# A change to a kernel

A Trainium2 kernel in raw Bass. Each change is traced through the code before it is run; then its result is given, and at the end why.

## The inputs

From the reference program:

~~~python
kernel_name = 'mk_decoder_postln_d2_seqx_r4_e1c7a7'
~~~

The reference program's inputs, by name, type and shape:

~~~text
x: float32 [8, 256, 256]
ctx_1024: float32 [8, 120, 256]
mask_BxSxS2_ik0: int32 [8, 256, 120]
L0_attn_W_Q: float32 [16, 64, 256]
L0_attn_W_K: float32 [16, 64, 256]
L0_attn_W_V: float32 [16, 64, 256]
L0_attn_W_O: float32 [16, 256, 64]
L0_xattn_W: float32 [256, 256]
L0_xattn_b: float32 [256]
L0_ffn_gate_w: float32 [256, 8]
L0_ffn_dense_1_w: float32 [8, 1024, 256]
L0_ffn_dense_1_b: float32 [8, 1024]
L0_ffn_dense_2_w: float32 [8, 256, 512]
L0_ffn_dense_2_b: float32 [8, 256]
L1_attn_Wq: float32 [256, 256]
L1_attn_Wk: float32 [256, 256]
L1_attn_Wv: float32 [256, 256]
L1_attn_gate_w: float32 [256, 256]
L1_attn_gate_b: float32 [256]
L1_attn_p_w: float32 [256, 256]
L1_attn_p_b: float32 [256]
L1_attn_out_w: float32 [256, 256]
L1_attn_out_b: float32 [256]
L1_attn_clock_w: float32 [256, 16]
L1_attn_clock_b: float32 [16]
L1_attn_ln1_g: float32 [256]
L1_attn_ln1_b: float32 [256]
L1_attn_ln2_g: float32 [256]
L1_attn_ln2_b: float32 [256]
L1_attn_mlp_w1: float32 [256, 1024]
L1_attn_mlp_b1: float32 [1024]
L1_attn_mlp_w2: float32 [1024, 256]
L1_attn_mlp_b2: float32 [256]
L1_xattn_Wq: float32 [256, 256]
L1_xattn_Wk: float32 [256, 256]
L1_xattn_Wv: float32 [256, 256]
L1_xattn_Wp: float32 [256, 256]
L1_xattn_bp: float32 [256]
L1_ffn_W_r: float32 [256, 256]
L1_ffn_W_k: float32 [256, 256]
L1_ffn_W_v: float32 [256, 256]
L1_ffn_mu_r: float32 [256]
L1_ffn_mu_k: float32 [256]
~~~

## The kernel

This version passes the check below. Parts that the changes do not touch are left out, as marked.

~~~python
import concourse.bass as bass
from concourse import mybir
from contextlib import ExitStack
import numpy as np
F32 = mybir.dt.float32
I32 = mybir.dt.int32
U32 = mybir.dt.uint32
ALU = mybir.AluOpType
ACT = mybir.ActivationFunctionType
AX = mybir.AxisListType
B, S, D = 8, 256, 256
S2 = 120
P = 128
KD = D // P
GB = 2
G = B // GB
GT = GB * S
NT = GT // P
TILES = B * S // P
# ... lines 20 to 23 left out
NE, FF = 8, 512
FC = FF // P
W1, W2 = KD * 2 * FF, FC * D
# ... lines 27 to 32 stand in the diff
HX, DHX = 4, 64
CAUSAL = P + S
CONTEXT = 40672
AHEAD_ROWS = 3
class Memory:
    WORDS = 48 * 1024
    def __init__(self, nc, ctx):
        self.words = ctx.enter_context(nc.sbuf_tensor("words", [P, self.WORDS], F32))
        self.psum = ctx.enter_context(nc.psum_tensor("bank", [P, 8 * 512], F32))
        self.bank = [self.psum[:, i * 512:(i + 1) * 512] for i in range(8)]
        self.mark, self.limit = 0, self.WORDS
# ... lines 44 to 46 left out
    def sem(self, name):
        s = self.free.pop() if self.free else self.ctx.enter_context(self.nc.semaphore(name))
        self.used.append(s)
        return s
    def take(self, shape, dt=F32):
        n = int(np.prod(shape[1:]))
        assert self.mark + n <= self.limit, (shape, self.mark)
        v = cut(self.words, self.mark, shape[1:], shape[0])
        self.mark += n + n % 2
        return v if dt == F32 else v.bitcast(dt)
# ... lines 57 to 110 left out
def load_expert(sp, dram, keep, e):
# ... lines 112 to 117 left out
    sp.dma_start(b2[:, e * D:(e + 1) * D], dram["b2"][e:e + 1, :].to_broadcast([P, D])).then_inc(done, 16)
def attention_layers(nc, dram, memory, keep):
    with ExitStack() as ctx:
        sb = memory.take
        bank = memory.bank
        sem = memory.sem
        w1, w2, b1, b2 = keep["experts"]
        ident = keep["ident"]
# ... lines 126 to 138 left out
        memory.mark = max(memory.mark, keep["behind"])
# ... lines 140 to 149 left out
        maski, maskf = sb([P, NT, S2], I32), sb([P, NT, S2])
        qx = sb([P, KD, GT])
        probx, probxt = sb([P, NT, S2]), sb([S2, NT, P])
        negx, sumx, invx = (sb([P, NT]) for _ in range(3))
        x2t = sb([P, KD, GT])
        fifth = x2t[:, :, :].rearrange("p k n -> p (k n)")[:, 0:2 * CAUSAL].rearrange("p (n c) -> p n c", n=2)
        score8, top8 = sb([P, NT, NE]), sb([P, NT, 8])
# ... lines 157 to 163 stand in the diff
        length, end, spare = sb([P, NE]), sb([P, NE]), sb([P, NE])
# ... lines 165 to 171 stand in the diff
        weights, xloaded, loaded, const, rowsout = (sem(f"a_{n}") for n in ("weights", "xloaded", "loaded", "const", "rowsout"))
        chunk, ev_act, ev_dve = sem("chunk"), sem("ev_act"), sem("ev_dve")
# ... lines 174 to 176 left out
        xlogit, xshift, xexp, xtp, xtc = (sem(n) for n in ("xlogit", "xshift", "xexp", "xtp", "xtc"))
        gmm, gread, gdiff, gexp = sem("gmm"), sem("gread"), sem("gdiff"), sem("gexp")
        tables, chosen, counted, ranked = sem("tables"), sem("chosen"), sem("counted"), sem("ranked")
        hotlow, hothigh, lasthigh, placed, gathered, selected, sourced = (sem(n) for n in (
            "hotlow", "hothigh", "lasthigh", "placed", "tabled", "selected", "sourced"))
        n1, n2 = Norm(memory, "n1"), Norm(memory, "n2")
        filled, restqueries, routed = sem("a_filled"), sem("a_restqueries"), sem("routed")
# ... lines 184 to 223 left out
        def hot(n):
            quarter = OH // 2
            if n < quarter:
                return firsthots[:, n, :, :]
            if n < 3 * quarter:
                return weighthots[:, n - quarter, :, :]
            if n < 4 * quarter:
                return tokenhots[:, n - 3 * quarter, :, :]
            if n < 6 * quarter:
                return latehots[:, n - 4 * quarter, :, :]
            return (firsthots if n < 7 * quarter else tokenhots)[:, n % quarter, :, :]
# ... lines 235 to 239 left out
        def _(sp):
            def load_x(g):
                sp.dma_start(xt[:, :, :], dram["xt"].rearrange("(k p) n -> p k n", p=P)[:, :, bass.ts(g, GT)]).then_inc(xloaded, 16)
            def load_rest(g):
# ... lines 244 to 246 left out
                sp.dma_start(memt[:, :, :, :].rearrange("p k b s -> p k (b s)"),
                             dram["ctxt"].rearrange("(k p) n -> p k n", p=P)[:, :, bass.ts(g, GB * S2)]).then_inc(loaded, 16)
# ... lines 249 to 257 left out
            for g in range(G):
# ... lines 259 to 261 left out
                else:
                    sp.wait_ge(zcopied, UNITS * G)
                    sp.dma_start(b1[:, :, :], dram["b1"].rearrange("p (e c) -> p e c", e=NE)).then_inc(keep["b1load"], 16)
# ... lines 265 to 279 left out
        def _(pool):
# ... lines 281 to 285 left out
            pool.affine_select(out=ident[:, :], in_=ident[:, :], compare_op=ALU.not_equal, fill=1.0, base=0,
                               pattern=[[-1, P]], channel_multiplier=1)
            for c in (0, S):
                pool.affine_select(out=mask0[:, c:c + P], in_=mask0[:, c:c + P], compare_op=ALU.is_ge,
                                   fill=-1e10, base=0, pattern=[[-1, P]], channel_multiplier=1)
            pool.drain()
# ... lines 292 to 299 stand in the diff
            pool.affine_select(out=earlier[:, :], in_=earlier[:, :], compare_op=ALU.is_ge, fill=0.0, base=-1,
                               pattern=[[1, P]], channel_multiplier=-1)
            pool.drain()
            pool.nop().then_inc(tables, 1)
            def one_hot(n, both_parts=True):
                r, t = n % 2, n // 2
                if n >= 3 * OH:
# ... lines 307 to 313 stand in the diff
                pool.wait_ge(n.stats, FINAL + b + 1)
# ... lines 315 to 354 left out
            pool.wait_ge(routed, 1)
            pool.wait_ge(rowsout, 16 * NT * G)
            for j in range(AHEAD_ROWS):
                pool.indirect_dma_start(keep["e_rows"][:, j, :], None, dram["x2"][:, :],
                                        bass.IndirectOffsetOnAxis(ap=keep["source"][:, j:j + 1], axis=0)).then_inc(keep["gathered"][j], 16)
        @block.tensor
        def _(pe):
# ... lines 362 to 641 left out
        def _(act):
# ... lines 643 to 645 left out
            def exponentials(g, i):
                act.wait_ge(shifted, UNITS * g + i + 1)
                for n in range(2):
                    for t in range(2):
                        c = slice(t * P, t * P + P * (t + 1))
                        last = act.activation(weights_of(i)[:, n, c], weights_of(i)[:, n, c], ACT.Exp,
                                              bias=negmax[:, i % SLOTS0, n, t:t + 1], scale=-1.0,
# ... lines 653 to 665 left out
            def last_rows(n, b, source, out):
                act.wait_ge(n.turned, NT * FINAL + b + 1)
                act.activation(out[:, :, batch(b)], both_of(source), ACT.Copy).then_inc(n.copied, 1)
            def last_queries(b):
                act.wait_ge(xmm, KD * FINAL + b + 1)
                act.activation(qx[:, 0, batch(b)], both_of(QUERIED[b])[:, 0, :], ACT.Identity, bias=bx[:, 0:1])
                act.activation(qx[:, 1, batch(b)], both_of(QUERIED[b])[:, 1, :], ACT.Identity, bias=bx[:, 1:2]).then_inc(lastqueries, 1)
# ... lines 673 to 681 left out
            def last_gate(b):
                act.wait_ge(gdiff, FINAL + b + 1)
                act.wait_ge(n2.rstd, FINAL + b + 1)
                for t in tiles_of(b):
                    last = act.activation(ge[:, t:t + 1], gd[:, t:t + 1], ACT.Exp, scale=n2.inv[:, t:t + 1])
                last.then_inc(gexp, 1)
            def last_hots(b):
                hots = range(3 * OH + OH // 2 * b, 3 * OH + OH // 2 * (b + 1))
                act.wait_ge(ranked, FINAL + b + 1)
                for n in hots:
                    r, t = n % 2, n // 2
                    act.wait_ge(placed, free_after(n))
# ... lines 694 to 702 stand in the diff
            for g in range(G):
                for p in range(TURNS):
# ... lines 705 to 718 left out
                for c in range(AHEAD, NCH + 1):
                    if c == TURN1:
                        rows_copy(g, n1, (2, 3), x1t)
                    if c == QUERIES:
                        act.wait_ge(xmm, KD * g + 1)
                        act.activation(qx[:, 0, :], bank[4][:, :], ACT.Identity, bias=bx[:, 0:1]).then_inc(qxr, 1)
# ... lines 725 to 754 left out
        def _(dve):
# ... lines 756 to 758 left out
            def masked_max(g, i):
# ... lines 760 to 762 left out
                for n in range(2):
                    for t in range(2):
                        c = slice(t * P, t * P + P * (t + 1))
                        last = dve.tensor_tensor_reduce(out=weights_of(i)[:, n, c], in0=bank[SCORES[i % 2][n]][:, c], in1=mask0[:, c],
                                                        scale=-DH0 ** -0.5, scalar=3e38, op0=ALU.add, op1=ALU.min,
# ... lines 768 to 775 left out
            def choose(g, b=None):
                own = slice(0, NT) if b is None else slice(HALF0 * b, HALF0 * b + HALF0)
                tiles = slice(NT * g + own.start, NT * g + own.stop)
# ... lines 779 to 791 stand in the diff
                last.then_inc(chosen, 1)
            def rank(g, b=None):
                own = slice(0, NT) if b is None else slice(HALF0 * b, HALF0 * b + HALF0)
# ... lines 795 to 801 stand in the diff
                dve.tensor_reduce(place, picked[:, :, own, :], AX.X, ALU.add)
                dve.drain()
                dve.tensor_scalar(high[:, :, own], place, -(P - 1) / 2, 1 / P, ALU.add, ALU.mult)
                dve.drain()
                dve.tensor_scalar(high[:, :, own], high[:, :, own], ROUND, -ROUND, ALU.add, ALU.add)
                dve.drain()
                dve.scalar_tensor_tensor(low[:, :, tiles], high[:, :, own], -float(P), place, ALU.mult, ALU.add)
                dve.scalar_tensor_tensor(code[:, :, tiles], at, float(REGION), high[:, :, own], ALU.mult, ALU.add)
                dve.drain()
                dve.nop().then_inc(ranked, 1)
            def columns():
                dve.tensor_scalar(length[:, :], bank[SUMMED[1]][:, HALF0 * NE:HALF0 * NE + NE], (P - 1) / 2, 1 / P, ALU.add, ALU.mult)
                dve.drain()
                dve.tensor_scalar(length[:, :], length[:, :], ROUND, -ROUND, ALU.add, ALU.add)
                dve.drain()
# ... lines 817 to 823 stand in the diff
                dve.tensor_reduce(owner[:, :], passed[:, :, :], AX.X, ALU.add)
                dve.drain()
                dve.tensor_copy(keep["owner"][:, :], owner[:, :])
                dve.tensor_tensor(passed[:, :, :], passed[:, :, :], spare[:, 0:NE - 1].unsqueeze(1).to_broadcast([P, SLOT_TILES, NE - 1]), ALU.mult)
                dve.drain()
                dve.tensor_reduce(column[:, :], passed[:, :, :], AX.X, ALU.add)
                dve.drain()
                dve.tensor_tensor(column[:, :], column[:, :], number[:, :], ALU.add)
                dve.drain()
                dve.tensor_scalar(passed[:, :, 0], column[:, :], index[:, 0:1], None, ALU.is_equal).then_inc(selected, 1)
# ... lines 834 to 846 left out
            def last_rows(n, b, out):
                dve.drain()
                dve.wait_ge(n.rstd, FINAL + b + 1)
                for t in tiles_of(b):
                    dve.tensor_scalar(out(t), n.y[:, t, :], n.mv[:, t, 0:1], n.inv[:, t:t + 1],
                                      ALU.subtract, ALU.mult).then_inc(n.normed, 1)
            def last_max(b):
                dve.drain()
                dve.wait_ge(lastlogits, b + 1)
                for i, t in enumerate(tiles_of(b)):
                    dve.tensor_tensor_reduce(out=probx[:, t, :], in0=bank[HEADS[b]][:, i * S2:(i + 1) * S2], in1=maskf[:, t, :],
                                             scale=-1.0, scalar=3e38, op0=ALU.add, op1=ALU.min, accum_out=negx[:, t:t + 1]).then_inc(xshift, 1)
# ... lines 859 to 870 left out
            def last_gate(b):
# ... lines 872 to 880 left out
                dve.tensor_tensor(gd[:, h], top8[:, h, 1], top8[:, h, 0], ALU.subtract).then_inc(gdiff, 1)
                dve.drain()
                dve.tensor_copy(keep["at"][:, NT * FINAL + HALF0 * b:NT * FINAL + HALF0 * b + HALF0, :], at8[:, h, 0:2])
            def last_shares(b):
                h, tiles = slice(HALF0 * b, HALF0 * b + HALF0), slice(NT * FINAL + HALF0 * b, NT * FINAL + HALF0 * b + HALF0)
# ... lines 886 to 896 left out
            for g in range(G):
# ... lines 898 to 920 left out
                for c in range(AHEAD, NCH + 1):
# ... lines 922 to 933 left out
                    if c == LOGITS:
                        dve.drain()
                        for t in range(NT):
                            dve.wait_ge(xlogit, NT * g + t + 1)
                            dve.tensor_tensor_reduce(out=probx[:, t, :], in0=bank[6 + t % 2][:, 0:S2], in1=maskf[:, t, :],
                                                     scale=-1.0, scalar=3e38, op0=ALU.add, op1=ALU.min, accum_out=negx[:, t:t + 1]).then_inc(xshift, 1)
# ... lines 940 to 949 left out
                    if c == GATE:
                        dve.wait_ge(gmm, g + 1)
                        dve.tensor_copy(score8[:, :, :], bank[2][:, 0:NT * NE].rearrange("p (t e) -> p t e", t=NT)).then_inc(gread, 1)
# ... lines 953 to 958 left out
                        dve.tensor_tensor(gd[:, :], top8[:, :, 1], top8[:, :, 0], ALU.subtract).then_inc(gdiff, 1)
                        dve.drain()
                        dve.tensor_copy(keep["at"][:, NT * g:NT * (g + 1), :], at8[:, :, 0:2])
# ... lines 962 to 985 left out
            rank(FINAL, 0)
# ... lines 987 to 990 left out
            rank(FINAL, 1)
            columns()
# ... lines 993 to 999 stand in the diff
    with ExitStack() as ctx:
        sb = memory.take
        bank = memory.bank
        sem = memory.sem
# ... lines 1004 to 1011 stand in the diff
        gate, value, sig = (sb([P, FF]) for _ in range(3))
        hidden, wfix = sb([P, 2, FF]), sb([P, 2, W1])
# ... lines 1014 to 1021 stand in the diff
        BANKG, BANKV, BANKY, BANKR = (0, 1), (2, 3), (4, 5), (6, 7)
        block = ctx.enter_context(nc.Block(no_gpsimd_drain=True))
        @block.sync
        def _(sp):
            for e in range(NE):
                sp.wait_ge(expload[e % EARLY], 48 * (e // EARLY + 1))
                sp.sem_inc(ready, 1)
                if e == 0:
                    sp.wait_ge(gathered[0], 16)
                    sp.wait_ge(gathered[1], 16)
# ... lines 1032 to 1036 left out
            sp.dma_start(keep["l_brow"][:, :, :], dram["rows"].rearrange("(o r) n -> o r n", o=1).to_broadcast([P, 3, D])).then_inc(keep["rows"], 16)
# ... lines 1038 to 1042 left out
        def _(pool):
            def gather(j):
                pool.indirect_dma_start(rows[:, j % AHEAD_ROWS, :], None, dram["x2"][:, :],
                                        bass.IndirectOffsetOnAxis(ap=source[:, j:j + 1], axis=0)).then_inc(gathered[j % AHEAD_ROWS], 16)
            def copy_values(j):
# ... lines 1048 to 1051 left out
                elif j == ARRIVING:
                    pool.wait_ge(ready, NE)
                if j >= 2:
                    pool.wait_ge(upvalue, j - 1)
                pool.tensor_copy(halves(wfix[:, j % 2, :], 1), halves(w1[:, bass.ds(e * W1, W1)], 1)).then_inc(vcopied, 1)
# ... lines 1057 to 1060 left out
            for j in range(SLOT_TILES):
                if j + 2 < SLOT_TILES:
                    if j + AHEAD_ROWS < SLOT_TILES:
# ... lines 1064 to 1077 stand in the diff
                pe.wait_ge(gathered[j % AHEAD_ROWS], 16 * (j // AHEAD_ROWS) + 16)
                for k in range(KD):
                    last = pe.transpose(bank[BANKR[j % 2]][:, k * P:(k + 1) * P], rows[:, j % AHEAD_ROWS, k * P:(k + 1) * P], ident[:, :])
                last.then_inc(rturned, 1)
            def owner_of(j):
                return pe.value_load(owneri[0:1, j:j + 1], min_val=0, max_val=NE - 1)
            def up(j, half):
# ... lines 1085 to 1094 left out
                last.then_inc((upgate, upvalue)[half], 1)
            def down_product(j, e):
                pe.wait_ge(hready, j + 1)
                if j >= 2:
                    pe.wait_ge(yread, j - 1)
# ... lines 1100 to 1120 left out
        def _(act):
# ... lines 1122 to 1124 left out
            def sigmoid(j):
                act.wait_ge(clipped, j + 1)
                act.activation(sig[:, :], gate[:, :], ACT.Sigmoid, scale=1.702).then_inc(gated, 1)
            def copy_weights(j):
# ... lines 1129 to 1132 left out
                elif j == ARRIVING:
                    act.wait_ge(ready, NE)
                if j >= 2:
                    act.wait_ge(upgate, j - 1)
                act.activation(halves(wfix[:, j % 2, :], 0), halves(w1[:, bass.ds(e * W1, W1)], 0), ACT.Copy).then_inc(wcopied, 1)
# ... lines 1138 to 1142 left out
            for j in range(SLOT_TILES):
                if j + 2 < SLOT_TILES:
                    copy_weights(j + 2)
                if j + 1 < SLOT_TILES:
# ... lines 1147 to 1166 stand in the diff
                s = j % 2
                dve.drain()
                dve.wait_ge(upgate, j + 1)
                for c in range(FC):
                    last = dve.tensor_scalar(gate[:, c * P:(c + 1) * P], bank[BANKG[s]][:, c * P:(c + 1) * P],
                                             bias[:, bass.ds(e * 2 * FC + c, 1)], 9.0, ALU.add, ALU.min)
                last.then_inc(clipped, 1)
                dve.wait_ge(upvalue, j + 1)
# ... lines 1175 to 1182 stand in the diff
                    dve.wait_ge(ystored[j % 2], 16 * (j // 2))
                dve.wait_ge(down, j + 1)
                dve.tensor_tensor(y[:, j % 2, :], bank[BANKY[j % 2]][:, 0:D], b2[:, bass.ds(e * D, D)], ALU.add).then_inc(yread, 1)
            e = owner_of(0)
            step(0, e)
            for j in range(SLOT_TILES):
                if j + 1 < SLOT_TILES:
                    following = owner_of(j + 1)
                    step(j + 1, following)
                result(j, e)
                e = following
def last_layers(nc, dram, memory, keep):
    with ExitStack() as ctx:
        sb = memory.take
        bank = memory.bank
        psum = memory.psum
        sem = memory.sem
# ... lines 1200 to 1207 left out
        ident = keep["ident"]
# ... lines 1209 to 1214 left out
        pmax, rden = sb([P, KD * GB]), sb([P, NT, H1])
# ... lines 1216 to 1222 stand in the diff
        n5, n6, n7 = (Norm(memory, n, keep["x"]) for n in ("n5", "n6", "n7"))
        n8, n9 = Norm(memory, "n8", keep["x"], turned=False), Norm(memory, "n9", keep["x"], product=False, turned=False)
        rows_in = keep["l_rows_in"]
# ... lines 1226 to 1250 left out
        lastsm, lastpxt = cut(heads, 0, (NT, HX * S2)), cut(heads, 1920, (NT, HX * P), S2)
# ... lines 1252 to 1258 stand in the diff
        ssready, rnr, turning, swung, roped = (sem(n) for n in ("ssready", "rnr", "turning", "swung", "roped"))
# ... lines 1260 to 1264 left out
        apart, mixed, kmm, relu, kact, rmm, rsig = (sem("l_" + n) for n in ("apart", "mixed", "kmm", "relu", "kact", "rmm", "rsig"))
# ... lines 1266 to 1292 left out
        def returned(g, n):
            return early_rows[n // NT][:, n % NT * D:n % NT * D + D] if g == 1 else back[:, n, :]
# ... lines 1295 to 1299 left out
        def both(n, b):
# ... lines 1301 to 1321 left out
        def _(sp):
# ... lines 1323 to 1339 stand in the diff
            def store(g):
# ... lines 1341 to 1343 left out
            for p in range(PERIODS):
# ... lines 1345 to 1347 left out
                if p == 0:
                    sp.dma_start(memt[:, :, :], dram["ctxt"].rearrange("(k p) n -> p k n", p=P)[:, :, bass.ts(LAST, GB * S2)]).then_inc(loaded, 16)
# ... lines 1350 to 1357 stand in the diff
                sp.wait_ge(n9.normed, t + 1)
                sp.dma_start(dram["out"].rearrange("(i p) n -> i p n", p=P)[NT * LAST + t], x(LAST, t)).then_inc(stored, 16)
# ... lines 1360 to 1377 stand in the diff
                pool.memset(mask1[:, :], 3e38)
# ... lines 1379 to 1388 left out
                pool.affine_select(out=maskx[:, :], in_=maskx[:, :], compare_op=ALU.is_ge, fill=-8e13, base=0,
                                   pattern=[[-1, S2]], channel_multiplier=1)
                pool.drain()
                pool.nop().then_inc(const, 1)
            def add_rest(g):
                pool.tensor_tensor(keep["x"][:, bass.ts(g, NT), :], keep["x"][:, bass.ts(g, NT), :], x1[:, :, :], ALU.add).then_inc(biased1, 1)
# ... lines 1395 to 1403 left out
                pool.tensor_tensor(powers[:, 2:4, h], powers[:, 0:2, h], minus_half[:, 2:4, h], ALU.pow).then_inc(n3.rstd, 1)
# ... lines 1405 to 1411 stand in the diff
                part = slice(HALF * D * b, HALF * D * b + HALF * D)
                pool.tensor_tensor(early_rows[0][:, part], early_rows[0][:, part], early_rows[1][:, part], ALU.add)
                own = keep["x"][:, NT + HALF * b:NT + HALF * b + HALF, :].rearrange("p t d -> p (t d)")
                pool.drain()
                pool.tensor_tensor(own, own, early_rows[0][:, part], ALU.add).then_inc(combined, 1)
# ... lines 1417 to 1423 left out
            for b in range(GB):
                pool.wait_ge(uready, b + 1)
                pool.tensor_tensor(csum[:, :, batch(b)], csum[:, :, batch(b)], clog[:, :, batch(b)], ALU.add).then_inc(clogged, 1)
                for t in range(NT)[rows_of(b)]:
                    if b:
                        scaled_rows(t - HALF)
                    pool.wait_ge(turning, t + 1)
# ... lines 1431 to 1438 stand in the diff
            pool.memset(x5t[:, :, :, 0:1], 0.0)
            for p in range(1, PERIODS):
# ... lines 1441 to 1462 left out
                if z is not None:
                    rstd(z, n7, 1)
                    pool.wait_ge(n7.copied, 2 * z + 2)
# ... lines 1466 to 1474 stand in the diff
                        pool.wait_ge(s1m, PAIRS1 * a + 2 * q + 2)
# ... lines 1476 to 1500 left out
            def older_norm(b):
                rstd(OTHER, n8, b)
                pool.drain()
                for t in range(HALF * b, HALF * b + HALF):
                    pool.tensor_scalar(x(OTHER, t), x(OTHER, t), n8.mv[:, t, 0:1], n8.inv[:, t:t + 1], ALU.subtract, ALU.mult).then_inc(n8.normed, 1)
# ... lines 1506 to 1514 left out
            pool.tensor_tensor(rl[:, :, :].rearrange("p k (b s) -> p (k b) s", b=GB), columns[:, :, 1:S + 1], columns[:, :, 0:S],
                               ALU.subtract).then_inc(apart, 1)
# ... lines 1517 to 1528 left out
        def _(pe):
# ... lines 1530 to 2029 left out
        def _(act):
# ... lines 2031 to 2035 left out
            def affine_copy(g, n, b, src, dst, gain, bias):
                act.wait_ge(n.turned, 2 * g + b + 1)
                for k in range(KD):
                    last = act.activation(half(dst, b)[:, k, :, :], turned_rows(src)[:, k, :, :], ACT.Identity,
                                          bias=cols[:, bias, k:k + 1], scale=cols[:, gain, k:k + 1])
                last.then_inc(n.copied, 1)
            def rectified(g, i, positive, size):
                c = FORMS[i]
                bias = cols[:, (BP, BCLK, BGATE)[c // 2], c % 2:c % 2 + 1]
# ... lines 2045 to 2047 left out
            def gelu(g, c):
                act.wait_ge(m1mm, MC * g + c + 1)
                source = FIRSTM1[c] if g == 0 else M1BANK[c % 4]
                act.activation(m1t[:, c, :], bank[source][:, :], ACT.Gelu, bias=bm1[:, c:c + 1]).then_inc(m1g, 1)
            def context_exp(g, b, banks=(6, 7), sm=sm):
                act.wait_ge(xshift, GB * g + b + 1)
                for i in range(HALF):
                    for h in range(HX):
                        n = 2 * i + h // 2
                        c = HX * (h % 2) + n
                        last = act.activation(sm[:, HALF * b + i, h * S2:(h + 1) * S2], bank[banks[h % 2]][:, n * S2:(n + 1) * S2], ACT.Exp,
                                              bias=xneg[:, b, c:c + 1], scale=DHX ** -0.5, accum_out=xsum[:, HALF * b + i, h:h + 1])
# ... lines 2060 to 2107 left out
            def first_rectified(b, i, positive, size):
                c = FORMS[i]
                bias = cols[:, (BP, BCLK, BGATE)[c // 2], c % 2:c % 2 + 1]
# ... lines 2111 to 2360 left out
            for b in range(2):
                act.wait_ge(rmm, NT * OTHER + b + 1)
                act.activation(rs[:, rows_of(b), :], both(4 + b, b), ACT.Tanh, scale=0.5).then_inc(rsig, 1)
# ... lines 2364 to 2386 left out
        def _(dve):
            dve.wait_ge(rows, NR * 16)
            def combine(g, n):
# ... lines 2390 to 2396 stand in the diff
                dve.drain()
                for t in tiles:
                    dve.bn_stats(n.bn[:, t, :], value(g, n, t))
                averages(n, tiles)
            def normalise(g, n, out, b=None):
                dve.wait_ge(n.rstd, g + 1 if b is None else 2 * g + b + 1)
                for t in range(NT) if b is None else range(HALF * b, HALF * b + HALF):
                    dve.tensor_scalar(out(t), value(g, n, t), n.mv[:, t, 0:1], n.inv[:, t:t + 1],
                                      ALU.subtract, ALU.mult).then_inc(n.normed, 1)
# ... lines 2406 to 2417 left out
            def mix(g, mu, dst):
# ... lines 2419 to 2423 left out
                last.then_inc(mixed, 1)
# ... lines 2425 to 2844 left out
            for t in range(NT):
                dve.wait_ge(n9.rstd, max(t, 1))
                dve.tensor_scalar(x(LAST, t), x(LAST, t), n9.mv[:, t, 0:1], n9.inv[:, t:t + 1], ALU.subtract, ALU.mult).then_inc(n9.normed, 1)
def decoder(nc, dram):
    with ExitStack() as ctx:
# ... lines 2850 to 2865 stand in the diff
        for name, shape in (("wqk", [P, KD, 2 * D]), ("wv1", [P, KD, D]), ("wgate", [P, KD, D]), ("wpp", [P, KD, D]), ("wclock", [P, KD, D]),
# ... lines 2867 to 2873 stand in the diff
        assert memory.mark <= Memory.WORDS - 6016
# ... lines 2875 to 2878 left out
        memory.mark = first
# ... lines 2880 to 2882 left out
        memory.mark, memory.limit = keep["behind"], CONTEXT
        expert_layer(nc, dram, memory, keep)
        memory.free = keep["cleared"]
        memory.mark, memory.limit = last, Memory.WORDS - 6016
# ... lines 2887 to 2923 left out
def kernel(**inputs):
# ... lines 2925 to 2927 left out
    arrays, dram = {}, {}
    for name, a in laid_out({k: np.asarray(v) for k, v in inputs.items()}).items():
        a = np.ascontiguousarray(a)
# ... lines 2931 to 2937 stand in the diff
    decoder(nc, dram)
    result = run_bass_kernel_spmd(nc, [arrays], core_ids=[0])
    return result.results[0]["out_x"].reshape(B, S, D)
~~~

## The check

Each version is built for the chip and then run in the instruction-level simulator with its race detector on. The run must end, and the outputs must be finite and agree with the reference within bounds. A version can fail by a data race, a semaphore race, a deadlock, NaN or inf, wrong values, a read of memory that it has not written, or a refusal by the build. The simulator fills memory that was never written with NaN and refuses most reads of bytes that still belong to an earlier tile. The race detector takes semaphore waits and drains, with what follows from them, as order. Queue order serves between TensorE's matmuls and transposes, except in the row-tile case below; on another engine it does not order a compute instruction's write after an earlier compute instruction's read, whatever the distance. It also counts as data races, when nothing orders them, two engines on one PSUM bank and 32-partition quadrant, reads included; two matmuls from different row tiles of one tiling mode into one bank and quadrant; and two Pool instructions in which different Q7 cores both read or both write the same 16 partitions, the cores being counted from each operand's start partition. A wait on an engine's compute instruction covers its earlier compute instructions. Most reads of SBUF or PSUM bytes last written under another tensor's name are refused, padding included.

## Change 1, to the kernel above

~~~diff
--- before.py
+++ after.py
@@ -27,6 +27,7 @@
 EARLY = 3
 SLOT_TILES = 2 * B * S // P + NE - 1
 SLOTS = SLOT_TILES * P
+RETURNED = -(-SLOTS // (B * S)) * B * S
 H1, DH1 = 16, 16
 M1 = 4 * D
 MC = M1 // P
@@ -157,7 +158,7 @@
         at8 = sb([P, NT, 8], U32)
         gd, ge, gq = (sb([P, NT]) for _ in range(3))
         lane, earlier, ones = sb([P, P]), sb([P, P]), sb([P, P])
-        token, expert, number = sb([P, TILES]), sb([P, NT, NE]), sb([P, SLOT_TILES])
+        token, expert, number = sb([P, 2, TILES]), sb([P, NT, NE]), sb([P, SLOT_TILES])
         both, running = sb([P, NT, NE]), sb([P, TILES + 1, NE])
         picked, high = sb([P, 2, NT, NE]), sb([P, 2, NT])
         code, low = sb([P, 2, TILES]), sb([P, 2, TILES])
@@ -165,7 +166,7 @@
         passed = sb([P, SLOT_TILES, NE - 1])
         owner, column = sb([P, SLOT_TILES]), sb([P, SLOT_TILES])
         index, table = sb([P, 1]), sb([P, P])
-        untoken = sb([P, NT])
+        untoken = sb([P, 2, NT])
         ROUND = 1.5 * 2 ** 23
         REGION = B * S // P
         qweights, kweights, vweights = (sem(f"a_{n}weights") for n in "qkv")
@@ -292,8 +293,9 @@
             pool.nop().then_inc(const, 1)
             pool.memset(earlier[:, :], 1.0)
             pool.memset(ones[:, :], 1.0)
-            for v, pattern, step in ((lane, [[1, P]], 0), (number, [[1, SLOT_TILES]], 0), (token, [[P, TILES]], 1), (index, [[1, 1]], 1)):
+            for v, pattern, step in ((lane, [[1, P]], 0), (number, [[1, SLOT_TILES]], 0), (index, [[1, 1]], 1)):
                 pool.iota(v[:, :], pattern=pattern, base=0, channel_multiplier=step, allow_small_or_imprecise_dtypes=True)
+            pool.iota(token[:, :, :], pattern=[[B * S, 2], [P, TILES]], base=RETURNED, channel_multiplier=1, allow_small_or_imprecise_dtypes=True)
             pool.iota(expert[:, :, :], pattern=[[0, NT], [1, NE]], base=0, channel_multiplier=0,
                       allow_small_or_imprecise_dtypes=True)
             pool.drain()
@@ -307,7 +309,7 @@
                     pool.wait_ge(placed, free_after(n))
                 pool.tensor_scalar(hot(n)[:, 0, :], lane[:, :], low[:, r, t:t + 1], None, ALU.is_equal).then_inc(hotlow, 1)
                 if both_parts:
-                    pool.tensor_scalar(hot(n)[:, 1, :], lane[:, :], code[:, r, t:t + 1], token[:, t:t + 1],
+                    pool.tensor_scalar(hot(n)[:, 1, :], lane[:, :], code[:, r, t:t + 1], token[:, r, t:t + 1],
                                        ALU.is_equal, ALU.mult).then_inc(hothigh, 1)
             def last_rstd(n, b):
                 h = slice(HALF0 * b, HALF0 * b + HALF0)
@@ -694,9 +696,9 @@
                     act.activation(hot(n)[:, 1, :], lane[:, :], ACT.Abs, bias=code[:, r, t:t + 1], scale=-1.0)
                 act.drain()
                 for n in hots:
-                    t = n // 2
-                    act.activation(hot(n)[:, 1, :], hot(n)[:, 1, :], ACT.Relu, bias=token[:, t:t + 1],
-                                   scale=untoken[:, t - 3 * NT:t - 3 * NT + 1]).then_inc(lasthigh, 1)
+                    r, t = n % 2, n // 2
+                    act.activation(hot(n)[:, 1, :], hot(n)[:, 1, :], ACT.Relu, bias=token[:, r, t:t + 1],
+                                   scale=untoken[:, r, t - 3 * NT:t - 3 * NT + 1]).then_inc(lasthigh, 1)
             act.dma_start(xt[:, :, :], dram["xt"].rearrange("(k p) n -> p k n", p=P)[:, :, 0:GT]).then_inc(xloaded, 16)
             for c in range(0, NCH, 2):
                 leave(0, c)
@@ -779,13 +781,13 @@
                 if g == 0:
                     dve.memset(running[:, 0, :], 0.0)
                 if g == FINAL and b == 0:
-                    dve.tensor_scalar(untoken[:, :], token[:, 3 * NT:], -1.0, None, ALU.mult)
+                    dve.tensor_scalar(untoken[:, :, :], token[:, :, 3 * NT:], -1.0, None, ALU.mult)
                 dve.drain()
                 for r in range(2):
-                    dve.tensor_tensor(keep["chosen"][:, r, tiles, :], expert[:, own, :],
+                    dve.tensor_tensor(keep["chosen"][:, r, own, :], expert[:, own, :],
                                       keep["at"][:, tiles, r:r + 1].to_broadcast([P, own.stop - own.start, NE]), ALU.is_equal)
                 dve.drain()
-                dve.tensor_tensor(both[:, own, :], keep["chosen"][:, 0, tiles, :], keep["chosen"][:, 1, tiles, :], ALU.add)
+                dve.tensor_tensor(both[:, own, :], keep["chosen"][:, 0, own, :], keep["chosen"][:, 1, own, :], ALU.add)
                 for t in range(own.start, own.stop):
                     dve.drain()
                     last = dve.tensor_tensor(running[:, NT * g + t + 1, :], running[:, NT * g + t, :], both[:, t, :], ALU.add)
@@ -795,7 +797,7 @@
                 tiles, number = slice(NT * g + own.start, NT * g + own.stop), own.stop - own.start
                 dve.wait_ge(counted, g + 1 + (b or 0))
                 for r in range(2):
-                    dve.tensor_tensor(picked[:, r, own, :], keep["chosen"][:, r, tiles, :],
+                    dve.tensor_tensor(picked[:, r, own, :], keep["chosen"][:, r, own, :],
                                       bank[3 if b is None else SUMMED[b]][:, 0:number * NE].rearrange("p (t e) -> p t e", t=number), ALU.mult)
                 dve.drain()
                 place, at = keep["rank"][:, :, tiles], keep["at"][:, tiles, :].rearrange("p t r -> p r t")
@@ -817,7 +819,6 @@
                 dve.tensor_tensor_scan(end[:, :], ones[:, 0:NE], length[:, :], 0.0, ALU.mult, ALU.add)
                 dve.tensor_scalar(spare[:, :], length[:, :], -1.0, float(REGION), ALU.mult, ALU.add)
                 dve.drain()
-                dve.tensor_tensor(keep["base"][:, :], end[:, :], length[:, :], ALU.subtract)
                 dve.tensor_tensor(passed[:, :, :], number[:, :].unsqueeze(2).to_broadcast([P, SLOT_TILES, NE - 1]),
                                   end[:, 0:NE - 1].unsqueeze(1).to_broadcast([P, SLOT_TILES, NE - 1]), ALU.is_ge)
                 dve.drain()
@@ -993,7 +994,14 @@
             dve.wait_ge(placed, 4 * OH)
             dve.tensor_copy(table[:, :], bank[1][:, 0:P]).then_inc(gathered, 1)
             dve.wait_ge(sourced, 1)
-            dve.tensor_copy(keep["source"][:, :], bank[0][:, 0:SLOT_TILES]).then_inc(routed, 1)
+            dve.tensor_copy(keep["source"][:, :], bank[0][:, 0:SLOT_TILES])
+            dve.drain()
+            dve.tensor_scalar(keep["source"][:, :], keep["source"][:, :], B * S - 1, None, ALU.bitwise_and).then_inc(routed, 1)
+            dve.tensor_scalar(owner[:, :], number[:, :], float(P), index[:, 0:1], ALU.mult, ALU.add)
+            dve.drain()
+            dve.scalar_tensor_tensor(owner[:, :], bank[0][:, 0:SLOT_TILES], 0.0, owner[:, :], ALU.is_equal, ALU.mult)
+            dve.drain()
+            dve.tensor_tensor(keep["home"][:, :], bank[0][:, 0:SLOT_TILES], owner[:, :], ALU.add)
             last_shares(0)
             last_shares(1)
 def expert_layer(nc, dram, memory, keep):
@@ -1004,8 +1012,7 @@
         alone = memory.alone
         w1, w2, b1, b2 = keep["experts"]
         bias = b1[:, :, :].rearrange("p e c -> p (e c)")
-        ident, chosen, rank, base, owneri, source = (keep[n] for n in ("ident", "chosen", "rank", "base", "owner", "source"))
-        first = sb([P, 2, TILES])
+        ident, owneri, source, home = (keep[n] for n in ("ident", "owner", "source", "home"))
         ARRIVING = 20
         assert memory.mark == keep["rows_mark"]
         rows, rowst = sb([P, AHEAD_ROWS, D]), sb([P, 2, KD, P])
@@ -1014,8 +1021,8 @@
         y = sb([P, 2, D])
         expload, b1load, ready = keep["expload"], keep["b1load"], sem("e_ready")
         rturned, rcopied = sem("rturned"), sem("rcopied")
-        gathered, ystored = keep["gathered"], [sem(f"ystored{s}") for s in range(2)]
-        upgate, upvalue, clipped, gated, mixed, hready = (sem(n) for n in ("upgate", "upvalue", "clipped", "gated", "mixed", "hready"))
+        gathered, ystored = keep["gathered"], keep["ystored"]
+        upgate, upvalue, clipped, gated, hready = (sem(n) for n in ("upgate", "upvalue", "clipped", "gated", "hready"))
         down, yread, wcopied, vcopied = (sem(n) for n in ("down", "yread", "wcopied", "vcopied"))
         def halves(weights, half):
             return weights.rearrange("p (k n) -> p k n", k=KD)[:, :, half * FF:(half + 1) * FF]
@@ -1064,14 +1071,12 @@
                         pool.wait_ge(rturned, j + 1)
                         gather(j + AHEAD_ROWS)
                     copy_values(j + 2)
-                pool.wait_ge(gated, j + 1)
-                pool.tensor_tensor(sig[:, :], gate[:, :], sig[:, :], ALU.mult).then_inc(mixed, 1)
-            pool.tensor_copy(keep["l_at"][:, :, :], keep["slot"][:, :, 0:NT])
+                pool.wait_ge(yread, j + 1)
+                pool.indirect_dma_start(dram["y2"][:, :], bass.IndirectOffsetOnAxis(ap=home[:, j:j + 1], axis=0),
+                                        y[:, j % 2, :], None).then_inc(ystored[j % 2], 16)
             pool.memset(keep["l_minus_half"][:, :, :], -0.5)
             pool.memset(keep["l_eps"][:, :], EPS)
             pool.drain()
-            for s in range(2):
-                pool.wait_ge(ystored[s], 16 * ((SLOT_TILES + 1 - s) // 2))
         @block.tensor
         def _(pe):
             def turn_rows(j):
@@ -1147,20 +1152,10 @@
                     sigmoid(j + 1)
                 if j + 2 < SLOT_TILES:
                     copy_rows(j + 2)
-                act.wait_ge(yread, j + 1)
-                act.dma_start(dram["y2"].rearrange("(j p) n -> p j n", p=P)[:, j, :], y[:, j % 2, :]).then_inc(ystored[j % 2], 16)
         @block.vector
         def _(dve):
             dve.wait_ge(b1load, 16)
             dve.tensor_scalar(b1[:, :, FC:2 * FC], b1[:, :, FC:2 * FC], 1.0, None, ALU.add)
-            for r in range(2):
-                dve.tensor_tensor(chosen[:, r, :, :], chosen[:, r, :, :], base[:, :].unsqueeze(1).to_broadcast([P, TILES, NE]), ALU.mult)
-            dve.drain()
-            dve.tensor_reduce(first[:, :, :], chosen[:, :, :, :], AX.X, ALU.add)
-            dve.drain()
-            dve.scalar_tensor_tensor(rank[:, :, :], first[:, :, :], float(P), rank[:, :, :], ALU.mult, ALU.add)
-            dve.drain()
-            dve.tensor_copy(keep["slot"][:, :, :], rank[:, :, :])
             def owner_of(j):
                 return dve.value_load(owneri[0:1, j:j + 1], min_val=0, max_val=NE - 1)
             def step(j, e):
@@ -1175,8 +1170,9 @@
                 for c in range(FC):
                     dve.tensor_scalar(value[:, c * P:(c + 1) * P], bank[BANKV[s]][:, c * P:(c + 1) * P],
                                       bias[:, bass.ds(e * 2 * FC + FC + c, 1)], 10.0, ALU.add, ALU.min)
-                dve.drain()
-                dve.wait_ge(mixed, j + 1)
+                dve.wait_ge(gated, j + 1)
+                dve.tensor_tensor(sig[:, :], gate[:, :], sig[:, :], ALU.mult)
+                dve.drain()
                 dve.scalar_tensor_tensor(hidden[:, s, :], value[:, :], -8.0, sig[:, :], ALU.max, ALU.mult).then_inc(hready, 1)
             def result(j, e):
                 if j >= 2:
@@ -1216,7 +1212,6 @@
         xmax, xneg = (sb([P, GB, 2 * HX]) for _ in range(2))
         xsum, xinv = (sb([P, NT, HX]) for _ in range(2))
         memt = sb([P, KD, GB * S2])
-        at = keep["l_at"]
         HALF = NT // 2
         n3, n4 = Norm(memory, "n3", keep["x"], product=False, turned=False), Norm(memory, "n4", keep["x"], product=False)
         n3.inv, n4.inv = powers[:, 2, :], powers[:, 3, :]
@@ -1252,7 +1247,7 @@
         lastxr, lastxk, lastrl, lastrs = (cut(gating, 1024 * i, dims) for i, dims in enumerate(((KD, GT), (KD, GT), (KD, GT), (NT, D))))
         early, rows = keep["early"], keep["rows"]
         weights, loaded, const, stored, biases = (sem(f"l_{n}") for n in ("weights", "loaded", "const", "stored", "biases"))
-        backed = [sem(f"backed{n}") for n in range(2 * NT)]
+        backed = [[sem(f"backed{o}_{t}") for t in range(NT)] for o in range(2)]
         fmm, fmread, qkmm, sqd, vmm, vcop = (sem(n) for n in ("fmm", "fmread", "qkmm", "sqd", "vmm", "vcop"))
         lgate, clr, gcr, ginv, uready, clogged, pmaxed, pexp, sumr, lsum, qsum, qfr, kfr = (sem(n) for n in (
             "lgate", "clr", "gcr", "ginv", "uready", "clogged", "pmaxed", "pexp", "sumr", "lsum", "qsum", "qfr", "kfr"))
@@ -1323,17 +1318,30 @@
             def load(done, pairs):
                 for dst, src in pairs:
                     sp.dma_start(dst[:, :, :], dram[src].rearrange("(k p) n -> p k n", p=P)).then_inc(done, 16)
-            def load_context(g):
+            def load_context(g, following=None):
                 if g:
                     sp.wait_ge(xs, GB * g)
                 sp.dma_start(kxt[:, :, :], dram["kx"].rearrange("g p (k n) -> g p k n", k=KD)[g]).then_inc(cloaded, 16)
+                if following is not None:
+                    load_returned(following)
                 if g:
                     sp.wait_ge(xav, 4 * g)
                 sp.dma_start(vx[:, :, :], dram["vx"].rearrange("g p (b n) -> g p b n", b=GB)[g]).then_inc(cloaded, 16)
+            def load_returned(g):
+                if g >= 2:
+                    sp.wait_ge(vmm, NT * (g - 1) + NT)
+                    sp.wait_ge(qkmm, NT * (g - 1) + NT)
+                for n in (r * NT + t for t in range(NT) for r in range(2)):
+                    first = RETURNED + n // NT * B * S + (NT * g + n % NT) * P
+                    sp.dma_start(returned(g, n), dram["y2"][first:first + P, :]).then_inc(backed[g % 2][n % NT], 16)
+            for s in range(2):
+                sp.wait_ge(keep["ystored"][s], 16 * ((SLOT_TILES + 1 - s) // 2))
+            load_returned(0)
             for g in range(G - 1):
                 sp.wait_ge(ckr, 2 * g + 2)
                 sp.dma_start(dram["kx"][g], keptk[:, g, :]).then_inc(cstored, 16)
                 sp.dma_start(dram["vx"][g], keptv[:, g, :]).then_inc(cstored, 16)
+            load_returned(1)
             sp.wait_ge(n3.stats, 2)
             load(weights, ((wout, "wout"), (wm1, "wm1"), (wm2, "wm2"), (wxq, "wxq"), (wxk, "wxk"), (wxv, "wxv"), (wxp, "wxp"),
                            (wr, "wr"), (wk2, "wk2"), (wv2, "wv2")))
@@ -1350,8 +1358,10 @@
                     sp.wait_ge(cstored, 16 * 2 * (G - 1))
                     sp.wait_ge(ckr, 2 * (G - 1))
                     load_context(0)
+                if p == 1:
+                    load_returned(2)
                 if z is not None:
-                    load_context(z + 1)
+                    load_context(z + 1, 3 if p == 2 else None)
             store(G - 3)
             store(OTHER)
             for t in range(NT):
@@ -1360,18 +1370,10 @@
             sp.wait_ge(stored, 16 * NT * G)
         @block.gpsimd
         def _(pool):
-            def gather(g):
-                if g > 0:
-                    pool.tensor_copy(at[:, :, :], keep["slot"][:, :, bass.ts(g, NT)])
-                    pool.drain()
-                for n in (r * NT + t for t in range(NT) for r in range(2)):
-                    pool.indirect_dma_start(returned(g, n), None, dram["y2"][:, :],
-                                            bass.IndirectOffsetOnAxis(ap=at[:, n // NT, n % NT:n % NT + 1], axis=0)).then_inc(backed[n], 16)
             def add_rows(g, r, out):
                 for t in range(NT):
                     last = pool.tensor_tensor(out(t), x(g, t), brow[:, r, :], ALU.add)
                 return last
-            gather(0)
             def constants():
                 pool.memset(ones[:, :], 1.0)
                 pool.memset(tiny[:, :], 1e-8)
@@ -1405,7 +1407,7 @@
             def scaled_rows(b):
                 for t in range(NT)[rows_of(b)]:
                     for r in range(2):
-                        pool.wait_ge(backed[r * NT + t], 2 * 16)
+                        pool.wait_ge(backed[1][t], 32)
                         pool.tensor_scalar(returned(1, r * NT + t), returned(1, r * NT + t), keep["weight"][:, NT + t, r:r + 1], None, ALU.mult)
                 pool.drain()
             def summed_rows(b):
@@ -1431,8 +1433,6 @@
                     pool.tensor_tensor(firstrb[:, t, :], firstrb[:, t, :], firstra[:, t, :], ALU.add).then_inc(swung, 1)
                     if b:
                         summed_rows(t - HALF)
-                if b == 0:
-                    gather(1)
             front_rstd(1, 0)
             front_rstd(1, 1)
             pool.wait_ge(n3.normed, 2 * NT)
@@ -1466,9 +1466,6 @@
                     columns = x5t[:, :, :, :].rearrange("p k b s -> p (k b) s")
                     pool.tensor_tensor(rl[:, :, :].rearrange("p k (b s) -> p (k b) s", b=GB), columns[:, :, 1:S + 1], columns[:, :, 0:S],
                                        ALU.subtract).then_inc(apart, 1)
-                if a is not None and a + 1 < G:
-                    pool.wait_ge(vmm, NT * a + NT)
-                    gather(a + 1)
                 if a is not None:
                     pool.wait_ge(n4.normed, NT * a + NT)
                     for q in range(1, NT + 1):
@@ -2390,7 +2387,7 @@
                 t = n % NT
                 if n >= NT:
                     dve.drain()
-                dve.wait_ge(backed[n], 16 * g + 16)
+                dve.wait_ge(backed[g % 2][t], 32 * (g // 2) + 32)
                 dve.scalar_tensor_tensor(x(g, t), returned(g, n), keep["weight"][:, NT * g + t, n // NT:n // NT + 1],
                                          x(g, t), ALU.mult, ALU.add)
             def statistics(g, n, tiles=range(NT)):
@@ -2850,16 +2847,16 @@
         memory = Memory(nc, ctx)
         keep = {"x": memory.take([P, TILES, D])}
         keep["weight"] = memory.take([P, TILES, 2])
-        keep["slot"] = memory.take([P, 2, TILES], I32)
         keep["ident"] = memory.take([P, P])
         last = memory.mark
         keep["at"] = memory.take([P, TILES, 2])
-        keep["chosen"], keep["rank"], keep["base"] = memory.take([P, 2, TILES, NE]), memory.take([P, 2, TILES]), memory.take([P, NE])
-        keep["owner"], keep["source"] = (memory.take([P, SLOT_TILES], I32) for _ in range(2))
+        keep["chosen"], keep["rank"] = memory.take([P, 2, NT, NE]), memory.take([P, 2, TILES])
+        keep["owner"], keep["source"], keep["home"] = (memory.take([P, SLOT_TILES], I32) for _ in range(3))
         first = memory.mark
         keep["experts"] = (memory.take([P, NE * W1]), memory.take([P, NE * W2]), memory.take([P, NE, 2 * FC]), memory.take([P, NE * D]))
         keep["behind"] = memory.mark
-        keep["rows_mark"] = memory.mark + 2 * TILES
+        keep["rows_mark"] = memory.mark
+        keep["ystored"] = [memory.sem(f"ystored{s}") for s in range(2)]
         keep["e_rows"] = cut(memory.words, keep["rows_mark"], (AHEAD_ROWS, D))
         keep["gathered"] = [memory.sem(f"gathered{s}") for s in range(AHEAD_ROWS)]
         memory.mark = Memory.WORDS - 6016
@@ -2867,7 +2864,7 @@
                             ("bm1", [P, MC]), ("cols", [P, 9, KD]), ("rope", [P, 2, 3 * DH1 // 2]), ("parity", [P, 2]), ("brow", [P, 3, D])):
             keep["l_" + name] = memory.take(shape)
         keep["l_minus_half"], keep["l_eps"] = memory.take([P, 4, NT]), memory.take([P, NT])
-        keep["l_at"], keep["l_rows_in"] = memory.take([P, 2, NT], I32), memory.take([P, 2 * 1024])
+        keep["l_rows_in"] = memory.take([P, 2 * 1024])
         assert memory.mark <= Memory.WORDS
         memory.mark = CONTEXT
         keep["l_ctx"] = tuple(memory.take(shape) for shape in ([P, KD, D], [P, KD, D], [P, KD, (B - GB) * S2]))
@@ -2931,7 +2928,7 @@
         arrays[f"in_{name}"] = a
         dram[name] = nc.dram_tensor(f"in_{name}", a.shape, mybir.dt.from_np(a.dtype), kind="ExternalInput").ap()
     dram["x2"] = nc.dram_tensor("x2_rows", (B * S, D), F32, kind="Internal").ap()
-    dram["y2"] = nc.dram_tensor("y2_slots", (SLOTS, D), F32, kind="Internal").ap()
+    dram["y2"] = nc.dram_tensor("y2_rows", (RETURNED + 2 * B * S, D), F32, kind="Internal").ap()
     dram["kx"] = nc.dram_tensor("kx_rows", (G - 1, P, KD * GB * S2), F32, kind="Internal").ap()
     dram["vx"] = nc.dram_tensor("vx_rows", (G - 1, S2, GB * D), F32, kind="Internal").ap()
     dram["out"] = nc.dram_tensor("out_x", (B * S, D), F32, kind="ExternalOutput").ap()
~~~

### Trace

1. The diff in order, without judgement.
 - `RETURNED` is new. `token` becomes [P, 2, TILES] and `untoken` [P, 2, NT]. The `token` iota gets a base and a two-level pattern.
 - The Pool and ACT one-hots index `token[:, r, t]`. `keep["chosen"]` shrinks to NT tiles and is indexed by `own`. `base` goes.
 - `keep["source"]` is masked. `owner` is reused to form `keep["home"]`.
 - The expert block drops `first`, `slot` and `mixed`. The DVE multiplies `sig`. Pool scatters `y` through `home`. ACT's store and Pool's closing `ystored` wait go.
 - In the last block SP waits for `ystored` and `load_returned` replaces Pool's `gather`. `backed` is regrouped.
 - `keep`, `rows_mark`, `l_at` and the shape of `y2` change.

2. Numbers. SLOT_TILES = 4096/128 + 7 = 39, SLOTS = 4992 and RETURNED = 3·2048 = 6144. The token value is 6144 + 2048r + 128t + p, at most 6144 + 2048 + 1920 + 127 = 10239. `y2` has 6144 + 4096 = 10240 rows, so the largest index fits.

3. Does the mask recover the source row? 6144 and 2048 are multiples of 2048, so `& 2047` leaves 128t + p. An empty slot holds 0 and gives row 0. `source` is I32 after the copy, a drain separates copy and mask, and the mask carries `routed`, which Pool awaits before its gathers. The Trainium skill's page on DVE scalar operands says logical operations are exact on the 32-bit lane and an immediate is a raw pattern there. How the builder encodes the Python integer is not printed.

4. Home. `owner` = 128j + p from `number` and `index`. Then (bank0 == 0)·owner keeps it only for empty slots, and the sum with bank 0 is the home. Filled slots give 6144 to 10239, each pair once; empty slots give their own number, below 4992. All scatter rows are therefore distinct, including across DMAs. Each step takes one PSUM input, with drains between dependent ones. `number` inside `rank` is local there, so the outer tensor is the one read here. `home` is written after `routed`, but its first reader waits on `yread`, a later DVE increment, so that order closes.

5. One-hots. ACT forms Relu(token − token·|lane − code|): distance 0 gives token, 1 or more gives 0. For the final tiles t = 12..15, `t - 3 * NT` is 0..3 and `token[:, :, 12:]` matches [P, 2, 4]. Values need 14 bits through the PE; the one-hots are sliced from F32 memory where shown, and their left-out declaration cannot be checked.

6. `chosen` reuse: can `choose(g + 1)` overwrite what `rank(g)` reads? `choose` drains before the write. The calls sit in left-out lines; for the final group, halves 0:2 and 2:4 are disjoint. `both` and `picked` already have NT-sized per-group reuse. Nothing printed contradicts the order.

7. Layout. last = 4096 + 32 + 128 = 4256. Then at 32, chosen 64, rank 32 and three of 40 give first = 4504. The experts take 16384 + 8192 + 64 + 2048 = 26688, so behind = 31192. With `first` gone, `rows` is taken at `behind` and the assertion holds. The ahead rows now begin 32 words earlier relative to `behind`; the tensor there in attention is left out.

8. Expert loop on Pool. At j = 0: gather 3, copy values 2, wait yread 1, scatter 0. `result(0)` follows `step(1)`, whose values were copied before the loop or earlier. At j = 20, the value copy for 22 precedes the wait on yread 21, and `step(21)` needs only copy 21. At j = 38 nothing is copied. `result(2)` waits for ystored[0] ≥ 16, which scatter 0 gives; no cycle arises. The operand order output, output offset, input, no input offset fits a scatter.

9. DVE sigmoid product. `gated` follows `clipped`, which follows the `gate` writes, so `gate` has landed and ACT has read it. A drain comes before `hidden`. ACT's next write to `sig` needs the next `clipped`, which comes after the drain opening the next step. `hidden[:, s]` for j is written after `result(j - 2)` waited for `down` j − 1. Ordered.

10. Is the removed closing wait a hole? SP now waits ystored[0] ≥ 320 and ystored[1] ≥ 304, matching 20 and 19 scatters, before reading `y2`. No other engine in the last block waits on `ystored`. The final scatters read `y` at 31192 + 768 + 512 + 1536 + 1024 + 4096 = 39128..39639 and use `home` at 4464..4502. Early writers such as the kept context products have addresses in left-out lines. The overlap cannot be established; it stays the main doubt.

11. `backed`. Each group and tile gets two increments of 16. g = 0 waits 32 and g = 2 waits 64 on backed[0]; g = 1 and g = 3 do likewise on backed[1]. Both DMAs are always awaited in full. Group 2 loads after vmm and qkmm reach 8, group 3 after 12, so earlier waits are past. Pool's `scaled_rows` waits 32 on backed[1][t] for both rows. Counts agree.

12. SP blocking. `load_returned(2)` sits in period 1 before `load_context(z + 1)`; `load_returned(3)` sits between the kx and vx loads in period 2. Removed Pool code waited on vmm NT·a + NT for the same reuse, and the new code adds qkmm. The period assignment of `a` is left out, though Pool starts at p = 1 and gathers a + 1, consistent with a = p. No printed cycle appears. `load_returned(1)` follows ckr ≥ 6; earlier users of `early_rows` are not printed.

13. Weighing. Index arithmetic, uniqueness, counts and the expert pipeline close. The riskiest new access is the scatter from `y` through `home`: within the expert block it is closed by the `yread` wait and by `result`'s `ystored` wait, and its DRAM result by SP's 320 and 304. The remaining risk is a data race on reused SBUF at the last block's start. A pass is forecast.

Verdict before the run: it passes the check (chance of passing: 66 in 100).

### Result

The version passed the check. It also gave the right result on a Trainium2 chip.

## Why change 1 passed

A near version failed with a semaphore race:

~~~text
SemaphoreRace: SP (I-12868) increments semaphore 138:xexp from 16 to 32 and is not ordered after DVE (I-16245)'s wait for it >= 16, which can be met by SP (I-12860) (incremented it to 16) and also by this update: on hardware the wait may pass after either.
~~~

From that version to this one:

~~~diff
--- before.py
+++ after.py
@@ -1248,5 +1248,5 @@
         early, rows = keep["early"], keep["rows"]
         weights, loaded, const, stored, biases = (sem(f"l_{n}") for n in ("weights", "loaded", "const", "stored", "biases"))
-        backed = [sem(f"backed{n}") for n in range(2 * NT)]
+        backed = [[sem(f"backed{o}_{t}") for t in range(NT)] for o in range(2)]
         fmm, fmread, qkmm, sqd, vmm, vcop = (sem(n) for n in ("fmm", "fmread", "qkmm", "sqd", "vmm", "vcop"))
         lgate, clr, gcr, ginv, uready, clogged, pmaxed, pexp, sumr, lsum, qsum, qfr, kfr = (sem(n) for n in (
@@ -1331,15 +1331,16 @@
                 if g >= 2:
                     sp.wait_ge(vmm, NT * (g - 1) + NT)
+                    sp.wait_ge(qkmm, NT * (g - 1) + NT)
                 for n in (r * NT + t for t in range(NT) for r in range(2)):
                     first = RETURNED + n // NT * B * S + (NT * g + n % NT) * P
-                    sp.dma_start(returned(g, n), dram["y2"][first:first + P, :]).then_inc(backed[n], 16)
+                    sp.dma_start(returned(g, n), dram["y2"][first:first + P, :]).then_inc(backed[g % 2][n % NT], 16)
             for s in range(2):
                 sp.wait_ge(keep["ystored"][s], 16 * ((SLOT_TILES + 1 - s) // 2))
             load_returned(0)
-            load_returned(1)
             for g in range(G - 1):
                 sp.wait_ge(ckr, 2 * g + 2)
                 sp.dma_start(dram["kx"][g], keptk[:, g, :]).then_inc(cstored, 16)
                 sp.dma_start(dram["vx"][g], keptv[:, g, :]).then_inc(cstored, 16)
+            load_returned(1)
             sp.wait_ge(n3.stats, 2)
             load(weights, ((wout, "wout"), (wm1, "wm1"), (wm2, "wm2"), (wxq, "wxq"), (wxk, "wxk"), (wxv, "wxv"), (wxp, "wxp"),
@@ -1407,5 +1408,5 @@
                 for t in range(NT)[rows_of(b)]:
                     for r in range(2):
-                        pool.wait_ge(backed[r * NT + t], 2 * 16)
+                        pool.wait_ge(backed[1][t], 32)
                         pool.tensor_scalar(returned(1, r * NT + t), returned(1, r * NT + t), keep["weight"][:, NT + t, r:r + 1], None, ALU.mult)
                 pool.drain()
@@ -2387,5 +2388,5 @@
                 if n >= NT:
                     dve.drain()
-                dve.wait_ge(backed[n], 16 * g + 16)
+                dve.wait_ge(backed[g % 2][t], 32 * (g // 2) + 32)
                 dve.scalar_tensor_tensor(x(g, t), returned(g, n), keep["weight"][:, NT * g + t, n // NT:n // NT + 1],
                                          x(g, t), ALU.mult, ALU.add)
~~~

The easiest break is the pair of loads in flight ahead of their consumer. SP issues `load_returned(0)` and then `load_returned(1)`: back to back in the near version, and here with only the `ckr` waits and the context stores between them, none of which is a printed wait on DVE's read of group 0. The line that keeps this right is `backed = [[sem(f"backed{o}_{t}") for t in range(NT)] for o in range(2)]`: group 0 counts on `backed[0][t]`, group 1 on `backed[1][t]`.

The near version kept one semaphore per `n`, with DVE waiting for 16·g + 16. Its message names SP I-12860 raising the semaphore to 16 and SP I-12868 raising it to 32, while DVE waits for >= 16. The ids differ by 8, the number of loads in a group, so the semaphore printed as `xexp` is likely a reused one serving as `backed[n]`.

Now the first wait on each `backed[o][t]` is for 32, the full count of both rows, and groups 2 and 3 wait for 64. Reuse comes only with group 2, after `sp.wait_ge(vmm, NT * (g - 1) + NT)` reaches 8; for group 3 it reaches 12. That these values lie past the earlier waits runs through left-out lines; the detector accepted it.

The message says only that the wait for >= 16 can be met by either increment; the Trainium skill's DMA page advises one semaphore per in-flight slot. There, a sharing wait can pass before the earlier DMA has fully landed. The version passed in simulation and gave the right result on a chip.

The trace in hindsight. The forecast was right. Step 11 decided it: two increments of 16 per tile, waits of 32 and 64, and reuse held back by 8 and 12. It did not say why groups 0 and 1 need separate semaphores, and step 13 ranked the scatter above this. Step 4 is false in "Each step takes one PSUM input": the first, on `number` and `index`, takes none; the other two take one each.

Steps 6, 10 and 12 rested on left-out lines, and "consistent with a = p" was a guess. Step 11's "earlier waits are past" also needs unprinted producers of `vmm` and `qkmm`. The pass shows that the detector found no race in the overlap doubted in step 10, and the right results settle the operand encoding left open in step 3.

To carry over. When loads move to a queue that issues the next group before the consumer has waited for the last, check that a wait for the first count cannot also be met by the next group's increment. Unless the wait is for the full count of both, either separate semaphores must keep them apart, or the next group's increment must be ordered after the consumer's wait or after the increments which that wait counted.
